# A change to a kernel

A Trainium2 kernel in Tile. Each change is traced through the code before it is run; then its result is given, and at the end why.

## The kernel

This version passes the check below. Lines that stand in the diff are not repeated here, as marked.

~~~python
from collections import deque
from contextlib import ExitStack
import numpy as np
import concourse.bass as bass
import concourse.tile as tile
from concourse import mybir
from concourse.masks import make_identity
from concourse._compat import with_exitstack
F32 = mybir.dt.float32
I32 = mybir.dt.int32
AF = mybir.ActivationFunctionType
OP = mybir.AluOpType
P = 128
LN_EPS = 1e-5
RMS_EPS = 1e-6
MIN_NORM = 1e-15
MAX_ARG = float(np.float32(1 - 1e-7))
MAX_NORM = 1.0 - 0.004
SERIES_BELOW = 0.25
BANKS = 8
class Buf:
    def __init__(self, make, slot=None, bank=False):
        self.make, self.slot, self.bank = make, slot, bank
        self.ap, self.uses, self.left = None, [], 0
    def __getitem__(self, i):
        return self.tile()[i]
    def tile(self):
        if self.ap is None:
            self.ap = self.make()
        return self.ap
class Op:
    __slots__ = ("eng", "us", "run", "stream", "n", "need", "then", "at", "bufs", "opens")
    def __init__(self, eng, us, run, stream, n):
        self.eng, self.us, self.run, self.stream, self.n = eng, us, run, stream, n
# ... lines 35 to 41 stand in the diff
        self.ops = []
        self.streams.append(self.ops)
    def op(self, eng, us, run, w=(), r=()):
        o = Op(eng, us, run, len(self.streams) - 1, len(self.ops))
        before = set()
        for accesses, writes in ((r, False), (w, True)):
            for a in accesses:
                b, part = a if isinstance(a, tuple) else (a, None)
                if not b.uses and b.slot is not None:
                    ring = self.slots.setdefault(b.slot[0], deque(maxlen=b.slot[1]))
                    if len(ring) == b.slot[1]:
                        before.update(u[0] for u in ring[0].uses)
                    ring.append(b)
                for u, p, wr in b.uses:
                    if (wr or writes) and (p is None or part is None or p == part):
                        before.add(u)
        before.discard(o)
        touched = set()
        for accesses, writes in ((r, False), (w, True)):
            for a in accesses:
                b, part = a if isinstance(a, tuple) else (a, None)
                if b.bank and not b.uses:
                    o.opens = b
                b.uses.append((o, part, writes))
                if b not in touched:
                    touched.add(b)
                    b.left += 1
        o.bufs = [b for b in touched if b.bank]
        o.need = len(before)
# ... lines 71 to 76 stand in the diff
        banks = [0.0] * BANKS
        left = sum(len(ops) for ops in self.streams)
        first = 0
        while left:
            best = None
            for s in range(first, min(first + 5, len(queues))):
                for e, q in queues[s].items():
                    opened = False
                    for i, o in zip(range(self.AHEAD[e]), q):
                        if o.opens is not None and (opened or not banks):
                            opened = True
                            continue
                        if o.opens is not None and o.need:
                            opened = True
                        if o.need:
                            continue
                        t = max(clock[e], o.at, banks[0] if o.opens is not None else 0.0)
                        if best is None or (t, s, o.n) < best[0]:
                            best = (t, s, o.n), o
            (t, s, _), o = best
            queues[s][o.eng].remove(o)
            o.run()
            end = t + o.us
            clock[o.eng] = end
            if o.opens is not None:
# ... lines 102 to 112 stand in the diff
                first += 1
@with_exitstack
def kernel_body(
    ctx: ExitStack,
    tc: tile.TileContext,
    x: bass.AP,
    adj: bass.AP,
    nodemask: bass.AP,
    w_msg: bass.AP,
    w_ih: bass.AP,
    w_hh: bass.AP,
    b_ih: bass.AP,
    b_hh: bass.AP,
    epsilon: bass.AP,
    w1: bass.AP,
    b1: bass.AP,
    rms_w: bass.AP,
    w2: bass.AP,
    b2: bass.AP,
    att_w: bass.AP,
    att_b: bass.AP,
    a_w: bass.AP,
    a_b: bass.AP,
    out: bass.AP,
):
    nc = tc.nc
    B, N, D = x.shape
    L = w_msg.shape[0]
    H = w1.shape[1]
    assert 2 * N == P and D == 2 * P and H % P == 0 and B % 8 == 0
    NB = 4
    G = 2 * NB
    R = NB * P
    KD = D // P
# ... lines 147 to 153 stand in the diff
    small = ctx.enter_context(tc.tile_pool(name="small", bufs=2))
    psum = ctx.enter_context(tc.tile_pool(name="psum", bufs=BANKS, space=bass.MemoryType.PSUM))
    flow = Flow()
    quads = [slice(t * N, (t + 1) * N) for t in range(2)]
    def fixed(shape, name):
# ... lines 159 to 171 stand in the diff
        flow.op("DVE", 0.16 + 0.0011 * n, run, w, r)
    def act(n, run, w, r):
        flow.op("ACT", 0.16 + 0.001 * n, run, w, r)
    def pool(us, run, w, r=()):
        flow.op("POOL", us, run, w, r)
# ... lines 177 to 183 stand in the diff
    def tiles_of(t):
        return t.rearrange("p (b n) -> p b n", n=P)
    def over(t, n):
        return t.unsqueeze(1).to_broadcast([P, n, t.shape[-1]])
# ... lines 188 to 204 stand in the diff
    ones = const.tile([P, 1], F32, name="ones")
    nc.vector.memset(ones, 1.0)
    p_half = const.tile([P, NB], F32, name="p_half")
    nc.vector.memset(p_half, 0.5)
    m_half = const.tile([P, NB], F32, name="m_half")
    nc.vector.memset(m_half, -0.5)
    load(0)
    def gate_w(name):
        return fixed([P, KD, D], name)
    a12, na22, w_hn = gate_w("a12"), gate_w("na22"), gate_w("w_hn")
    a11, s1, s2, s3, s4, w_in = ([gate_w(f"{n}_{l}") for l in range(L)] for n in ("a11", "s1", "s2", "s3", "s4", "w_in"))
    wattT = gate_w("wattT")
    NV = 3 * KD
    NC = 2 * NV + 2 * KH
# ... lines 219 to 226 stand in the diff
            vecs[at:at + n, :], v.rearrange("(c p) -> c p", p=P)), [(vecs, at)])
        at += n
# ... lines 229 to 246 stand in the diff
    ps_c = bank("ps_cols")
    turn(lambda: nc.tensor.transpose(ps_c[:, :NC], vecs.tile(), ident[:NC, :NC]), [ps_c], [vecs, ident])
    dve(32, lambda: nc.vector.tensor_copy(cols.tile(), ps_c[:, :NC]), [cols], [ps_c])
    ps_n = bank("ps_nm")
    turn(lambda: nc.tensor.transpose(ps_n[:, :NBLK], nmr.tile(), ident[:NBLK, :NBLK]), [ps_n], [nmr, ident])
    dve(32, lambda: nc.vector.tensor_copy(nm.tile(), ps_n[:, :NBLK]), [nm], [ps_n])
    def halves():
        nc.vector.tensor_add(half_b[:, :2 * KD], cols[:, :2 * KD], cols[:, NV:NV + 2 * KD])
        nc.vector.tensor_copy(half_b[:, 2 * KD:], cols[:, NV + 2 * KD:2 * NV])
        nc.vector.tensor_scalar(half_b.tile(), half_b.tile(), 0.5, None, OP.mult)
    dve(300, halves, [half_b], [cols])
    def turned(src, nf, out_of):
        for i in range((nf + 3) // 4):
            n = min(4, nf - 4 * i)
            for k in range(KD):
                ps = bank("ps_w")
                raw = raw_of[src.tensor.name, i]
                for c in range(n):
                    turn(lambda ps=ps, raw=raw, c=c, k=k: nc.tensor.transpose(
                        ps[:, c * P:(c + 1) * P], raw[:, c, k * P:(k + 1) * P], ident.tile()), [ps], [raw, ident])
                out_of(i, k, ps)
    def hh_out(i, k, ps):
        if i == 0:
            dve(256, lambda: nc.vector.tensor_copy(a12[:, k, :], ps[:, :D]), [(a12, k)], [ps])
# ... lines 271 to 277 stand in the diff
    turned(w_hh, 3 * KD, hh_out)
    turned(w_ih, 3 * KD, ih_out)
    for l in range(L):
        ps = bank("ps_wmT")
        for e in range(KD):
            for k in range(KD):
# ... lines 284 to 293 stand in the diff
                for e in range(KD):
                    pe(n, lambda ps=ps, wmT=wmT, e=e, k=k, i=i, n=n: matmul(
                        ps[:, :n], wmT[:, e, k * P:(k + 1) * P], wihT[e][:, i * 512:i * 512 + n], e, KD),
                        [ps], [wmT, (wihT[e], i)])
                for dst, at in (((a11[l], 0), (a21, D)) if i == 0 else ((w_in[l], 0),)):
                    act(256, lambda ps=ps, k=k, dst=dst, at=at: nc.scalar.copy(dst[:, k, :], ps[:, at:at + D]),
                        [(dst, k)], [ps])
        def sums(e, us, l=l, a21=a21):
            v = nc.vector if e == "DVE" else nc.gpsimd
            for o, x0, x1 in ((s1[l], a21, na22), (s2[l], s1[l], a11[l]), (s3[l], a11[l], a21), (s4[l], a12, s2[l])):
                flow.op(e, us, lambda o=o, x0=x0, x1=x1: v.tensor_sub(o.tile(), x0.tile(), x1.tile()), [o], [x0, x1])
        sums("DVE", 0.7) if l == 0 else sums("POOL", 1.04)
    load(1)
    w1s = fixed([P, KD, H], "w1s")
    flow.op("ACT", 0.1, lambda: nc.scalar.dma_start(w1s.tile(), w1.rearrange("(k p) h -> p k h", p=P)), [w1s])
    w2s = fixed([P, KH, D], "w2s")
    flow.op("ACT", 0.1, lambda: nc.scalar.dma_start(w2s.tile(), w2.rearrange("(k p) d -> p k d", p=P)), [w2s])
    turned(att_w, KD, lambda i, k, ps: dve(256, lambda: nc.vector.tensor_copy(wattT[:, k, :], ps[:, :D]),
                                           [(wattT, k)], [ps]))
    def everywhere(v, n, name):
        t = fixed([P, n], name)
        flow.op("POOL", 0.8, lambda: nc.gpsimd.dma_start(
            t.tile(), bass.AP(tensor=v.tensor, offset=v.offset, ap=[[0, P], [1, n]])), [t])
        return t
    eps_c = everywhere(epsilon, 1, "eps_c")
    b2_r = everywhere(b2, D, "b2_r")
    wb_r = everywhere(att_b, D, "wb_r")
    a_r = everywhere(a_w, 2 * D, "a_r")
    ab_c = everywhere(a_b, 1, "ab_c")
    def bih(i):
        return cols[:, i:i + 1]
    def b1c(c):
        return cols[:, 2 * NV + c:2 * NV + c + 1]
    def rmsc(c):
        return cols[:, 2 * NV + KH + c:2 * NV + KH + c + 1]
    junk_d = fixed([P, D], "junk_d")
    junk_a = fixed([P, D], "junk_a")
    def group(g):
        s = g % NF
# ... lines 333 to 342 stand in the diff
            ps = bank("ps_T")
            for j in range(2):
                for c in range(KD):
                    turn(lambda j=j, c=c: nc.tensor.transpose(
                        ps[:, c * HR + j * P:c * HR + (j + 1) * P], src[:, 2 * n + j, c * P:(c + 1) * P], ident.tile()),
                        [ps], [(src, 2 * n + j)])
            act(512, lambda: nc.scalar.copy(dst[:, :, half(n)], blocks_of(ps.tile())), [(dst, n)], [ps])
        def rows_of(src, n):
            ps = bank("ps_hr")
            for j in range(2):
                for c in range(KD):
                    turn(lambda j=j, c=c: nc.tensor.transpose(
                        ps[:, j * D + c * P:j * D + (c + 1) * P],
                        src[:, c, (2 * n + j) * P:(2 * n + j + 1) * P], ident.tile()), [ps], [(src, n)])
            return ps
        def aggregate(dst, src, b0, n):
            ps = bank("ps_agg")
            for j in range(2):
                for c in range(KD):
                    pe(128, lambda j=j, c=c: matmul(
                        ps[:, c * HR + j * P:c * HR + (j + 1) * P], src[:, b0 + j, c * P:(c + 1) * P],
                        ed[:, 2 * n + j, :], 0, 1), [ps], [(src, b0 + j), ed])
            act(512, lambda: nc.scalar.copy(dst[:, :, half(n)], blocks_of(ps.tile())), [(dst, n)], [ps])
        def product(ps, w, v, first, last, r):
            for c in range(KD):
                for k in range(KD):
                    pe(256, lambda c=c, k=k: nc.tensor.matmul(
# ... lines 370 to 376 stand in the diff
                dve(256, lambda b=b: nc.vector.bn_stats(st[:, b, :], y[:, b, :]), [(st, b)], [(y, b)])
# ... lines 378 to 384 stand in the diff
                    [(o, b)], [(y, b), mv, rstd])
            return o
# ... lines 387 to 418 stand in the diff
                return t[0][:, t[1] * KD:(t[1] + 1) * KD, :]
            def minus(o, x0, x1, r):
                pool(1.04, lambda: nc.gpsimd.tensor_sub(view(o), x0(), x1()), [o], r)
            def of(t, n):
                return lambda: t[:, :, half(n)]
            def k_of(t, n):
                return lambda k: t[:, k, half(n)]
            def k_view(t):
                return lambda k: t[0][:, t[1] * KD + k, :]
            minus(t1, of(a, 1), of(a, 0), [a])
            minus(t2, of(h, 1), lambda: view(t1), [(h, 1), t1])
            minus(t3, of(h, 1), of(a, 1), [(h, 1), (a, 1)])
            minus(t4, lambda: view(t2), of(h, 0), [t2, (h, 0)])
            hnb = u("y", f"hnb{l}", (P, KD, R))
            for c in range(KD):
                ps = bank("p_hn")
                for k in range(KD):
                    pe(512, lambda ps=ps, c=c, k=k, h=h: matmul(
                        ps.tile(), w_hn[:, k, c * P:(c + 1) * P], h[:, k, :], k, KD), [ps], [w_hn, h])
# ... lines 438 to 447 stand in the diff
                for c in range(KD):
# ... lines 449 to 492 stand in the diff
            for j in range(2):
# ... lines 494 to 525 stand in the diff
                dve(512, lambda sq=sq: nc.vector.tensor_add(sqs.tile(), sqs.tile(), sq.tile()), [sqs], [sqs, sq])
        ps = bank("ps_ss")
        for b in range(NB):
            pe(1, lambda ps=ps, b=b: matmul(ps[:, b:b + 1], sqs[:, b * P:(b + 1) * P], ones, 0, 1), [ps], [sqs])
        ms, rms = tiny("ms"), tiny("rms")
        dve(4, lambda ps=ps: nc.vector.tensor_scalar(ms.tile(), ps[:, :NB], 1.0 / H, RMS_EPS, OP.mult, OP.add),
            [ms], [ps])
        pool(1.04, lambda: nc.gpsimd.tensor_tensor(rms.tile(), ms.tile(), m_half, OP.pow), [rms], [ms])
        ps_r = bank("ps_rms")
# ... lines 535 to 552 stand in the diff
                b = 2 * h + j
                for k in range(KH):
                    pe(256, lambda ps=ps, b=b, j=j, k=k: matmul(
                        ps[:, j * D:(j + 1) * D], hid[k][0][:, hid[k][1], b * P:(b + 1) * P], w2s[:, k, :], k, KH),
                        [ps], [hid[k], w2s])
# ... lines 558 to 569 stand in the diff
        dve(4, lambda: nc.vector.tensor_scalar(xn.tile(), xn.tile(), MIN_NORM, None, OP.max), [xn], [xn])
        dve(4, lambda: nc.vector.reciprocal(rn.tile(), xn.tile()), [rn], [xn])
        dve(4, lambda: nc.vector.tensor_scalar(xn.tile(), xn.tile(), MAX_ARG, None, OP.min), [xn], [xn])
        dve(4, lambda: nc.vector.tensor_scalar(fac.tile(), xn.tile(), -1.0, 1.0, OP.mult, OP.add), [fac], [xn])
        dve(4, lambda: nc.vector.reciprocal(fac.tile(), fac.tile()), [fac], [fac])
        dve(4, lambda: nc.vector.scalar_tensor_tensor(fac.tile(), xn.tile(), 1.0, fac.tile(), OP.add, OP.mult),
            [fac], [xn, fac])
        act(2600, lambda: nc.scalar.activation(fac.tile(), fac.tile(), AF.Ln), [fac], [fac])
        def series():
            nc.vector.tensor_mul(n2.tile(), xn.tile(), xn.tile())
            nc.vector.tensor_scalar(ser.tile(), n2.tile(), 1.0 / 13.0, None, OP.mult)
            for q in (11, 9, 7, 5, 3):
                nc.vector.scalar_tensor_tensor(ser.tile(), ser.tile(), 1.0 / q, n2.tile(), OP.add, OP.mult)
            nc.vector.tensor_scalar(ser.tile(), ser.tile(), 1.0, None, OP.add)
            nc.vector.tensor_scalar(near.tile(), xn.tile(), SERIES_BELOW, None, OP.is_lt)
        dve(1250, series, [n2, ser, near], [xn])
# ... lines 586 to 592 stand in the diff
        us = tiny("ss")
        sup = [bank("ps_sup") for _ in range(NB // 2)]
        for h in range(NB // 2):
            for j in range(2):
                b = 2 * h + j
                pe(256, lambda b=b, j=j, ps=sup[h]: matmul(
                    ps[:, j * D:(j + 1) * D], adjT[:, b, :], tan[:, b, :], 0, 1), [sup[h]], [adjT, (tan, b)])
            for j in range(2):
# ... lines 601 to 607 stand in the diff
        act(64, lambda: nc.scalar.activation(th.tile(), unb.tile(), AF.Tanh), [th], [unb])
        def onto_ball():
            nc.vector.tensor_mul(th.tile(), th.tile(), urn.tile())
            nc.vector.tensor_mul(un.tile(), th.tile(), un.tile())
            nc.vector.tensor_scalar(un.tile(), un.tile(), MIN_NORM, None, OP.max)
            nc.vector.reciprocal(un.tile(), un.tile())
            nc.vector.tensor_scalar(un.tile(), un.tile(), MAX_NORM, 1.0, OP.mult, OP.min)
            nc.vector.tensor_mul(th.tile(), th.tile(), un.tile())
        dve(4, lambda: nc.vector.reciprocal(urn.tile(), unb.tile()), [urn], [unb])
        dve(800, onto_ball, [th, un], [th, un, urn])
        y2 = rows("y", "y2")
        for b in range(NB):
# ... lines 620 to 629 stand in the diff
            pool(0.11, lambda h=h: nc.gpsimd.memset(ho[h][:, :, D:D + 1], 1.0), [(ho[h], 1)])
            for j in range(2):
# ... lines 632 to 639 stand in the diff
                b = 2 * h + j
# ... lines 641 to 652 stand in the diff
                lg[q], tiles_of(ps_e.tile())[q, :, q], ef[q, 1, :].unsqueeze(2).to_broadcast([N, NB, N]), OP.add),
                [(lg, t)], [ps_e, ef])
        act(256, lambda: nc.scalar.activation(lg.tile(), lg.tile(), AF.Exp, bias=ab_c.tile()), [lg], [lg, ab_c])
        for t in range(2):
            q = quads[t]
            dve(256, lambda q=q: nc.vector.tensor_mul(ed[q, :, q], lg[q], adjT[q, :, q]), [(ed, t)], [lg, adjT])
        y3 = rows("y", "y3")
        rd = tiny("rd")
        for b in range(NB):
            ps = bank("ps_att")
            pe(257, lambda ps=ps, b=b: matmul(ps[:, :D + 1], ed[:, b, :], ho[b // 2][:, b % 2, :], 0, 1),
               [ps], [ed, ho[b // 2]])
            dve(4, lambda ps=ps, b=b: nc.vector.reciprocal(rd[:, b:b + 1], ps[:, D:D + 1]), [(rd, b)], [ps])
# ... lines 666 to 672 stand in the diff
        group(g)
    flow.issue()
_INS = ['x', 'adj', 'nodemask', 'L0_gnn_weight', 'L0_gnn_w_ih', 'L0_gnn_w_hh', 'L0_gnn_b_ih', 'L0_gnn_b_hh',
        'L1_gnn_epsilon', 'L1_gnn_W1', 'L1_gnn_b1', 'L1_gnn_rms_weight', 'L1_gnn_W2', 'L1_gnn_b2',
        'L3_gnn_W_w', 'L3_gnn_W_b', 'L3_gnn_a_w', 'L3_gnn_a_b']
_OUTS = [((128, 64, 256), 'float32')]
def kernel(**inputs):
    import numpy as _np
    import concourse.bacc as _bacc
    import concourse.tile as _tile
    from concourse import mybir as _mybir
    from concourse.bass_utils import run_bass_kernel_spmd as _run
    nc = _bacc.Bacc("TRN2", target_bir_lowering=False, num_devices=1)
    arrays, args = {}, []
    for name in _INS:
        a = _np.ascontiguousarray(inputs[name])
        if a.ndim == 0:
            a = a.reshape(1)
        arrays[f"in_{name}_dram"] = a
        args.append(nc.dram_tensor(f"in_{name}_dram", a.shape, _mybir.dt.from_np(a.dtype), kind="ExternalInput").ap())
    for i, (shape, dtype) in enumerate(_OUTS):
        dt = _mybir.dt.from_np(_np.dtype(dtype))
        args.append(nc.dram_tensor(f"out_{i}_dram", shape, dt, kind="ExternalOutput").ap())
    with _tile.TileContext(nc) as tc:
        kernel_body(tc, *args)
    r = _run(nc, [arrays], core_ids=[0])
    got = tuple(r.results[0][f"out_{i}_dram"] for i in range(len(_OUTS)))
    return got[0]
~~~

## The check

Each version is built for the chip and then run in the instruction-level simulator with its race detector on. The run must end, and the outputs must be finite and agree with the reference within bounds. A version can fail by a data race, a semaphore race, a deadlock, NaN or inf, wrong values, a read of memory that it has not written, or a refusal by the build. The simulator fills memory that was never written with NaN and refuses most reads of bytes that still belong to an earlier tile. Tile gives a tile its slot at its first write; tiles of one tag take their slots in the order in which the code first writes them, while other ready work may be reordered; a deadlock over slots is found when the kernel is built.

## Change 1, to the kernel above

~~~diff
--- before.py
+++ after.py
@@ -35,7 +35,7 @@
         self.need, self.then, self.at, self.bufs, self.opens = 0, [], 0.0, (), None
 class Flow:
     AHEAD = {"PE": 32, "DVE": 10, "ACT": 10, "POOL": 4, "SP": 2}
-    HOP = 0.15
+    HOPS = {"from PE": 0.3, "to PE": 0.4, "else": 0.2}
     def __init__(self):
         self.streams, self.slots = [], {}
     def stream(self):
@@ -71,6 +71,10 @@
         for u in before:
             u.then.append(o)
         self.ops.append(o)
+    def hop(self, e, to):
+        if e == to:
+            return 0.0
+        return self.HOPS["from PE" if e == "PE" else "to PE" if to == "PE" else "else"]
     def issue(self):
         clock = dict.fromkeys(self.AHEAD, 0.0)
         queues = [{e: deque(o for o in ops if o.eng == e) for e in clock} for ops in self.streams]
@@ -102,11 +106,11 @@
                 banks.pop(0)
             for u in o.then:
                 u.need -= 1
-                u.at = max(u.at, end + (self.HOP if u.eng != o.eng else 0.0))
+                u.at = max(u.at, end + self.hop(o.eng, u.eng))
             for b in o.bufs:
                 b.left -= 1
                 if not b.left:
-                    banks.append(end + self.HOP)
+                    banks.append(end + self.hop(o.eng, "PE"))
                     banks.sort()
             left -= 1
             while first < len(queues) and not any(queues[first].values()):
@@ -147,7 +151,7 @@
     KH = H // P
     NG = B // G
     NBLK = B // 2
-    NF = 2
+    NF = 3
     HR = R // 2
     const = ctx.enter_context(tc.tile_pool(name="const", bufs=1))
     work = ctx.enter_context(tc.tile_pool(name="work", bufs=1))
@@ -159,13 +163,15 @@
         return Buf(lambda: const.tile(shape, F32, name=name))
     def bank(name):
         return Buf(lambda: psum.tile([P, 512], F32, tag="bank", name=name), bank=True)
+    def bufs(tag):
+        return 2 if tag == "h" else 1
     def unit(tag, s, name, shape=(P, R), bufs=1):
         t = f"{tag}{s}"
         return Buf(lambda: work.tile(list(shape), F32, tag=t, name=name, bufs=bufs), slot=(t, bufs))
     def matmul(o, lhsT, rhs, k, nk):
         nc.tensor.matmul(o, lhsT, rhs, start=(k == 0), stop=(k == nk - 1))
     def pe(n, run, w, r):
-        flow.op("PE", {512: 0.86, 256: 0.44, 257: 0.46, 128: 0.33}.get(n, 0.3), run, w, r)
+        flow.op("PE", {512: 0.86, 256: 0.435, 257: 0.44, 128: 0.23}.get(n, 0.3), run, w, r)
     def turn(run, w, r):
         flow.op("PE", 0.11, run, w, r)
     def dve(n, run, w, r):
@@ -177,7 +183,6 @@
     x_rows = x.rearrange("(g b t) n d -> g (t n) b d", b=NB, t=2)
     out_rows = out.rearrange("(g b t) n d -> g (t n) b d", b=NB, t=2)
     adj_blocks = adj.rearrange("(g b t) i j -> g t i b j", b=NB, t=2)
-    a_raw = [fixed([P, NB, P], f"a_raw{s}") for s in range(NF)]
     edge = [fixed([P, NB, P], f"edge{s}") for s in range(NF)]
     def blocks_of(t):
         return t.rearrange("p (b d) -> p b d", d=D)
@@ -188,17 +193,16 @@
     loads = {}
     def load(g):
         s = g % NF
-        xt = unit("x", s, f"x_{g}", (P, NB, D))
+        xt = unit("B", s, f"x_{g}", (P, NB, D))
         flow.op("SP", 4.0, lambda: nc.sync.dma_start(xt.tile(), x_rows[g]), [xt])
         for t in range(2):
             q = quads[t]
-            flow.op("SP", 3.0, lambda q=q, t=t: nc.sync.dma_start(a_raw[s][q, :, q], adj_blocks[g, t]),
-                    [(a_raw[s], t)])
+            flow.op("SP", 3.0, lambda q=q, t=t: nc.sync.dma_start(edge[s][q, :, q], adj_blocks[g, t]),
+                    [(edge[s], t)])
         loads[g] = xt
     flow.stream()
     for s in range(NF):
-        for t in (a_raw[s], edge[s]):
-            flow.op("POOL", 0.5, lambda t=t: nc.gpsimd.memset(t.tile(), 0.0), [t])
+        flow.op("POOL", 0.5, lambda t=edge[s]: nc.gpsimd.memset(t.tile(), 0.0), [edge[s]])
     ident_t = const.tile([P, P], F32, name="ident")
     make_identity(nc, ident_t)
     ident = Buf(lambda: ident_t)
@@ -219,8 +223,8 @@
     cols = fixed([P, NC], "cols")
     half_b = fixed([P, NV], "half_b")
     nm = fixed([P, NBLK], "nm")
-    vecs = unit("d", NF - 1, "vecs", (NC, P), 2)
-    nmr = unit("d", NF - 1, "nmr", (NBLK, P), 2)
+    vecs = fixed([NC, P], "vecs")
+    nmr = fixed([NBLK, P], "nmr")
     at = 0
     for v, n in ((b_ih, NV), (b_hh, NV), (b1, KH), (rms_w, KH)):
         flow.op("POOL", 0.8, lambda v=v, n=n, at=at: nc.gpsimd.dma_start(
@@ -229,18 +233,18 @@
     flow.op("POOL", 2.0, lambda: nc.gpsimd.dma_start(nmr.tile(), nodemask.rearrange("(k t) n -> k (t n)", t=2)), [nmr])
     S = NF - 1
     raw_of = {}
-    for src, eng, tags in ((w_hh, "SP", ("hT", "hT")), (w_ih, "ACT", ("xn", "xn")), (att_w, "ACT", ("t",))):
+    for src, eng, tags in ((w_hh, "SP", ("h", "h")), (w_ih, "ACT", ("A", "B")), (att_w, "ACT", ("adjT",))):
         nf = src.shape[0] // P
         q = {"SP": nc.sync, "ACT": nc.scalar}[eng]
         for i, tag in enumerate(tags):
             n = min(4, nf - 4 * i)
-            raw = unit(tag, S, f"raw_{src.tensor.name}{i}", (P, n, D), 2)
+            raw = unit(tag, S, f"raw_{src.tensor.name}{i}", (P, n, D), bufs(tag))
             flow.op(eng, 3.0 if eng == "SP" else 0.1, lambda raw=raw, src=src, i=i, n=n, q=q: q.dma_start(
                 raw.tile(), src.rearrange("(c p) d -> p c d", p=P)[:, 4 * i:4 * i + n, :]), [raw])
             raw_of[src.tensor.name, i] = raw
     wms = []
     for l in range(L):
-        wm = unit(("s1", "U", "V", "Z", "R")[l], S, f"wm{l}", (P, KD, D))
+        wm = unit("UVZRU"[l], S - l // 4, f"wm{l}", (P, KD, D))
         flow.op("ACT", 0.1, lambda wm=wm, l=l: nc.scalar.dma_start(
             wm.tile(), w_msg[l].rearrange("(k p) e -> p k e", p=P)), [wm])
         wms.append(wm)
@@ -271,7 +275,7 @@
             dve(256, lambda: nc.vector.tensor_scalar(na22[:, k, :], ps[:, D:], -1.0, None, OP.mult), [(na22, k)], [ps])
         else:
             dve(256, lambda: nc.vector.tensor_copy(w_hn[:, k, :], ps[:, :D]), [(w_hn, k)], [ps])
-    wihT = [unit(("x", "y")[k], S, f"wihT{k}", (P, 3 * D)) for k in range(KD)]
+    wihT = [unit(("agg", "y")[k], S, f"wihT{k}", (P, 3 * D)) for k in range(KD)]
     def ih_out(i, k, ps):
         n = 512 if i == 0 else D
         act(n, lambda: nc.scalar.copy(wihT[k][:, i * 512:i * 512 + n], ps[:, :n]), [(wihT[k], i)], [ps])
@@ -284,10 +288,10 @@
                 turn(lambda ps=ps, e=e, k=k, l=l: nc.tensor.transpose(
                     ps[:, (e * KD + k) * P:(e * KD + k + 1) * P], wms[l][:, k, e * P:(e + 1) * P], ident.tile()),
                     [ps], [wms[l], ident])
-        wmT = unit("hr", S, f"wmT{l}", (P, KD, D), 2)
+        wmT = unit("h", S, f"wmT{l}", (P, KD, D), 2)
         dve(512, lambda ps=ps, wmT=wmT: nc.vector.tensor_copy(
             wmT.tile(), ps.tile().rearrange("p (e d) -> p e d", d=D)), [wmT], [ps])
-        a21 = unit("d", S, f"a21_{l}", (P, KD, D), 2)
+        a21 = unit("AB"[l % 2], S, f"a21_{l}", (P, KD, D))
         for k in range(KD):
             for i, n in ((0, 2 * D), (1, D)):
                 ps = bank("ps_wmih")
@@ -333,10 +337,10 @@
         def tiny(name, shape=(P, NB), dt=F32):
             t = f"{name}{s}"
             return Buf(lambda: small.tile(list(shape), dt, tag=t, name=f"{name}_{g}"), slot=(t, 2))
-        def u(tag, name, shape=(P, R), bufs=1):
-            return unit(tag, s, f"{name}_{g}", shape, bufs)
-        def rows(tag, name, bufs=1):
-            return u(tag, name, (P, NB, D), bufs)
+        def u(tag, name, shape=(P, R)):
+            return unit(tag, s, f"{name}_{g}", shape, bufs(tag))
+        def rows(tag, name):
+            return u(tag, name, (P, NB, D))
         def half(n):
             return slice(n * HR, (n + 1) * HR)
         def feats_of(dst, src, n):
@@ -370,7 +374,7 @@
                         ps[:, c * HR:(c + 1) * HR], w[:, k, c * P:(c + 1) * P], v(k),
                         start=first and c == k == 0, stop=last and c == k == KD - 1, skip_group_check=True),
                         [ps], [w, r])
-        def layer_norm(y, name):
+        def layer_norm(y, tag, name):
             st, mv = tiny("st", (P, NB, 6)), tiny("mv", (P, NB, 2))
             ve, rstd = tiny("ve"), tiny("rstd")
             for b in range(NB):
@@ -378,7 +382,7 @@
                 dve(4, lambda b=b: nc.vector.bn_aggr(mv[:, b, :], st[:, b, :]), [(mv, b)], [(st, b)])
             pool(0.23, lambda: nc.gpsimd.tensor_scalar(ve.tile(), mv[:, :, 1], LN_EPS, None, OP.add), [ve], [mv])
             pool(1.04, lambda: nc.gpsimd.tensor_tensor(rstd.tile(), ve.tile(), m_half, OP.pow), [rstd], [ve])
-            o = rows("xn", f"x_{name}", 2)
+            o = rows(tag, f"x_{name}")
             for b in range(NB):
                 dve(256, lambda b=b: nc.vector.tensor_scalar(
                     o[:, b, :], y[:, b, :], mv[:, b, 0:1], rstd[:, b:b + 1], OP.subtract, OP.mult),
@@ -387,32 +391,31 @@
         if g >= 2:
             load(g)
         xt = loads.pop(g)
-        araw, ed = a_raw[s], edge[s]
+        ed = edge[s]
+        ps = bank("ps_adjT")
+        for b in range(NB):
+            turn(lambda ps=ps, b=b: nc.tensor.transpose(ps[:, b * P:(b + 1) * P], ed[:, b, :], ident.tile()),
+                 [ps], [ed])
+        adjT = u("adjT", "adjT", (P, NB, P))
+        dve(512, lambda ps=ps: nc.vector.tensor_copy(adjT.tile(), tiles_of(ps.tile())), [adjT], [ps])
         for t in range(2):
             q = quads[t]
-            dve(128, lambda q=q: nc.vector.tensor_scalar(ed[q, :, q], araw[q, :, q], 0.0, None, OP.not_equal),
-                [(ed, t)], [(araw, t)])
-        ps = bank("ps_adjT")
-        for b in range(NB):
-            turn(lambda ps=ps, b=b: nc.tensor.transpose(ps[:, b * P:(b + 1) * P], araw[:, b, :], ident.tile()),
-                 [ps], [araw])
-        adjT = u("adjT", "adjT", (P, NB, P))
-        dve(512, lambda ps=ps: nc.vector.tensor_copy(adjT.tile(), tiles_of(ps.tile())), [adjT], [ps])
-        hT = u("hT", "hT", (P, KD, R), 2)
-        agg = u("agg", "agg", (P, KD, R))
+            dve(128, lambda q=q: nc.vector.tensor_scalar(ed[q, :, q], ed[q, :, q], 0.0, None, OP.not_equal),
+                [(ed, t)], [(ed, t)])
+        hT = u("h", "hT", (P, KD, R))
         for n in range(2):
             feats_of(hT, xt, n)
         def gated(l, h):
+            agg = u("agg", f"agg{l}", (P, KD, R))
+            hr = rows("B", f"hr{l}") if l else xt
             for n in range(2):
                 if l:
-                    hr = u("hr", f"hr{l}_{n}", (P, 2, D), 2)
                     ps = rows_of(h, n)
-                    act(512, lambda ps=ps, hr=hr: nc.scalar.copy(hr.tile(), blocks_of(ps.tile())), [hr], [ps])
-                    aggregate(agg, hr, 0, n)
-                else:
-                    aggregate(agg, xt, 2 * n, n)
-            hN = u("hT", f"hT{l}", (P, KD, R), 2)
-            tA, tB = (u("xn", f"t{i}_{l}", (P, 2 * KD, HR), 2) for i in "ab")
+                    act(512, lambda ps=ps, n=n: nc.scalar.copy(hr[:, 2 * n:2 * n + 2, :], blocks_of(ps.tile())),
+                        [(hr, 2 * n), (hr, 2 * n + 1)], [ps])
+                aggregate(agg, hr, 2 * n, n)
+            hN = u("h", f"hT{l}", (P, KD, R))
+            tA, tB = (u(i, f"t{i}_{l}", (P, 2 * KD, HR)) for i in "AB")
             t1, t2, t3, t4 = (tA, 0), (tA, 1), (tB, 0), (tB, 1)
             a = agg
             def view(t):
@@ -438,10 +441,9 @@
                 act(512, lambda ps=ps, c=c, hnb=hnb: nc.scalar.activation(
                     hnb[:, c, :], ps.tile(), AF.Identity, bias=half_b[:, 2 * KD + c:2 * KD + c + 1], scale=0.5),
                     [(hnb, c)], [ps, half_b])
-            p1, pu, pv, pw = bank("p_r1"), bank("p_u"), bank("p_v"), bank("p_w")
+            p1, pu, pv, pw, p4 = bank("p_r0"), bank("p_u"), bank("p_v"), bank("p_w"), bank("p_r1")
             p_in = [bank("p_in"), bank("p_in")]
-            u1, uu, uv, uz = (u(t, f"{t}_{l}", (P, KD, HR)) for t in ("s1", "U", "V", "Z"))
-            ur = u("R", f"R_{l}", (P, KD, HR))
+            uu, uw, uz, ur = (u(t, f"{t}_{l}", (P, KD, HR)) for t in "UVZR")
             def plus(o, ps, x):
                 dve(512, lambda: nc.vector.tensor_add(o.tile(), blocks_of(ps.tile()), x.tile()), [o], [ps, x])
             def tanh_half(o, src, i, r):
@@ -449,44 +451,49 @@
                     act(256, lambda c=c: nc.scalar.activation(
                         o[:, c, :], src(c), AF.Tanh, bias=half_b[:, i * KD + c:i * KD + c + 1], scale=0.5),
                         [(o, c)], [r, half_b])
-            def new_state(n, r_, z_):
-                t = u("t", f"t{l}_{n}", (P, KD, HR), 2)
-                d = u("d", f"d{l}_{n}", (P, KD, HR), 2)
+            def inplace(o):
+                return lambda c: o[:, c, :]
+            def new_n(n, t):
                 dve(512, lambda: nc.vector.scalar_tensor_tensor(
-                    t.tile(), r_.tile(), 1.0, hnb[:, :, half(n)], OP.add, OP.mult), [t], [r_, hnb])
+                    t.tile(), t.tile(), 1.0, hnb[:, :, half(n)], OP.add, OP.mult), [t], [t, hnb])
                 dve(512, lambda: nc.vector.tensor_add(t.tile(), blocks_of(p_in[n].tile()), t.tile()), [t], [t, p_in[n]])
                 for c in range(KD):
                     act(256, lambda c=c: nc.scalar.activation(t[:, c, :], t[:, c, :], AF.Tanh, bias=bih(2 * KD + c)),
                         [(t, c)], [(t, c), cols])
-                dve(512, lambda: nc.vector.tensor_sub(d.tile(), h[:, :, half(n)], t.tile()), [d], [(h, n), t])
+                dve(512, lambda: nc.vector.tensor_sub(hN[:, :, half(n)], h[:, :, half(n)], t.tile()), [(hN, n)], [(h, n), t])
+            def new_state(n, t, z):
                 dve(512, lambda: nc.vector.scalar_tensor_tensor(
-                    d.tile(), z_.tile(), 1.0, d.tile(), OP.add, OP.mult), [d], [d, z_])
+                    hN[:, :, half(n)], z.tile(), 1.0, hN[:, :, half(n)], OP.add, OP.mult), [(hN, n)], [(hN, n), z])
                 dve(512, lambda: nc.vector.scalar_tensor_tensor(
-                    hN[:, :, half(n)], d.tile(), 0.5, t.tile(), OP.mult, OP.add), [(hN, n)], [d, t])
+                    hN[:, :, half(n)], hN[:, :, half(n)], 0.5, t.tile(), OP.mult, OP.add), [(hN, n)], [(hN, n), t])
             product(p1, a11[l], k_of(a, 0), True, False, (a, 0))
-            act(512, lambda: nc.scalar.copy(u1.tile(), blocks_of(p1.tile())), [u1], [p1])
+            act(512, lambda: nc.scalar.copy(uu.tile(), blocks_of(p1.tile())), [uu], [p1])
             product(p_in[0], w_in[l], k_of(a, 0), True, True, (a, 0))
             product(p1, a12, k_of(h, 0), False, True, (h, 0))
             tanh_half(ur, lambda c: p1[:, c * HR:(c + 1) * HR], 0, p1)
+            new_n(0, ur)
             product(pu, s2[l], k_view(t2), True, True, t2)
-            plus(uu, pu, u1)
+            plus(uu, pu, uu)
+            product(pw, s1[l], k_view(t1), True, True, t1)
+            plus(uw, pw, uu)
             product(pv, s3[l], k_view(t3), True, False, t3)
-            plus(uv, pv, uu)
+            plus(uz, pv, uw)
+            product(p4, s4[l], k_of(h, 1), True, True, (h, 1))
+            plus(uw, p4, uw)
+            tanh_half(uw, inplace(uw), 0, uw)
+            tanh_half(uz, inplace(uz), 1, uz)
             product(p_in[1], w_in[l], k_of(a, 1), True, True, (a, 1))
+            new_n(1, uw)
             product(pv, na22, k_view(t4), False, True, t4)
-            plus(uz, pv, uu)
-            tanh_half(uz, lambda c: uz[:, c, :], 1, uz)
-            new_state(0, ur, uz)
-            product(pw, s1[l], k_view(t1), True, False, t1)
-            plus(uv, pw, uv)
-            product(pw, s4[l], k_of(h, 1), False, True, (h, 1))
-            plus(uu, pw, uu)
-            tanh_half(uu, lambda c: uu[:, c, :], 0, uu)
-            tanh_half(uv, lambda c: uv[:, c, :], 1, uv)
-            new_state(1, uu, uv)
+            plus(uu, pv, uu)
+            tanh_half(uu, inplace(uu), 1, uu)
+            new_state(1, uw, uz)
+            new_state(0, ur, uu)
             return hN
         for l in range(L):
             hT = gated(l, hT)
+        xr = rows("agg", "xr")
+        flow.op("SP", 4.0, lambda: nc.sync.dma_start(xr.tile(), x_rows[g]), [xr])
         y0 = rows("y", "y0")
         for n in range(2):
             ps = rows_of(hT, n)
@@ -494,32 +501,33 @@
                 b = 2 * n + j
                 blk = g * NB + b
                 dve(256, lambda ps=ps, b=b, j=j, blk=blk: nc.vector.scalar_tensor_tensor(
-                    y0[:, b, :], ps[:, j * D:(j + 1) * D], nm[:, blk:blk + 1], xt[:, b, :], OP.mult, OP.add),
-                    [(y0, b)], [ps, xt, nm])
+                    y0[:, b, :], ps[:, j * D:(j + 1) * D], nm[:, blk:blk + 1], xr[:, b, :], OP.mult, OP.add),
+                    [(y0, b)], [ps, xr, nm])
         for t in range(2):
             q = quads[t]
             dve(256, lambda q=q: nc.vector.scalar_tensor_tensor(
                 ed[q, :, q], ident[q, q].unsqueeze(1).to_broadcast([N, NB, N]), eps_c[q], adjT[q, :, q],
                 OP.mult, OP.add), [(ed, t)], [eps_c, adjT])
-        x1 = layer_norm(y0, "n0")
+        x1 = layer_norm(y0, "A", "n0")
+        aggm = u("agg", "aggm", (P, KD, R))
         for n in range(2):
-            aggregate(agg, x1, 2 * n, n)
+            aggregate(aggm, x1, 2 * n, n)
+        xb = rows("y", "xb")
+        pool(2.35, lambda: nc.gpsimd.tensor_tensor(xb.tile(), x1.tile(), over(b2_r.tile(), NB), OP.add), [xb], [x1, b2_r])
         hid = []
-        for i in range(KH // 4):
-            t = u("hT", f"hid{i}", (P, KD, R), 2)
+        for i, tag in enumerate(("h", "h", "B", "A")):
+            t = u(tag, f"hid{i}", (P, KD, R))
             hid += [(t, 0), (t, 1)]
-        for tag in ("hr", "t"):
-            hid += [(u(tag, f"hid_{tag}{i}", (P, 1, R), 2), 0) for i in range(2)]
         sqs = u("U", "sqs")
         for c in range(KH):
             ps = bank("ps_hid")
             for k in range(KD):
                 pe(512, lambda ps=ps, k=k, c=c: matmul(
-                    ps.tile(), w1s[:, k, c * P:(c + 1) * P], agg[:, k, :], k, KD), [ps], [w1s, agg])
+                    ps.tile(), w1s[:, k, c * P:(c + 1) * P], aggm[:, k, :], k, KD), [ps], [w1s, aggm])
             hc = hid[c]
             act(512, lambda ps=ps, hc=hc, c=c: nc.scalar.activation(
                 hc[0][:, hc[1], :], ps.tile(), AF.Identity, bias=b1c(c)), [hc], [ps, cols])
-            sq = u("d", f"sq{c}", bufs=2) if c else sqs
+            sq = u("ZR"[c % 2], f"sq{c}") if c else sqs
             pool(1.04, lambda hc=hc, sq=sq: nc.gpsimd.tensor_mul(sq.tile(), hc[0][:, hc[1], :], hc[0][:, hc[1], :]),
                  [sq], [hc])
             if c:
@@ -535,18 +543,16 @@
         for b in range(NB):
             turn(lambda b=b: nc.tensor.transpose(
                 ps_r[:, b * P:(b + 1) * P], rms[:, b:b + 1].to_broadcast([P, P]), ident.tile()), [ps_r], [rms])
-        xb = rows("x", "xb")
-        pool(2.35, lambda: nc.gpsimd.tensor_tensor(xb.tile(), x1.tile(), over(b2_r.tile(), NB), OP.add), [xb], [x1, b2_r])
         for c in range(KH):
             hc = hid[c]
             dve(512, lambda hc=hc, c=c: nc.vector.scalar_tensor_tensor(
                 hc[0][:, hc[1], :], hc[0][:, hc[1], :], rmsc(c), ps_r.tile(), OP.mult, OP.mult), [hc], [hc, ps_r, cols])
-            th = u(("s1", "V", "Z")[c % 3], f"th{c}")
+            th = u("VZR"[c % 3], f"th{c}")
             act(512, lambda hc=hc, th=th: nc.scalar.activation(th.tile(), hc[0][:, hc[1], :], AF.Tanh, scale=0.5),
                 [th], [hc])
             dve(512, lambda hc=hc, th=th: nc.vector.scalar_tensor_tensor(
                 hc[0][:, hc[1], :], th.tile(), 1.0, hc[0][:, hc[1], :], OP.add, OP.mult), [hc], [hc, th])
-        y1 = rows("y", "y1")
+        y1 = xb
         for h in range(NB // 2):
             ps = bank("ps_o1")
             for j in range(2):
@@ -558,12 +564,12 @@
             for j in range(2):
                 b = 2 * h + j
                 dve(256, lambda ps=ps, b=b, j=j: nc.vector.scalar_tensor_tensor(
-                    y1[:, b, :], ps[:, j * D:(j + 1) * D], 0.5, xb[:, b, :], OP.mult, OP.add), [(y1, b)], [ps, xb])
-        x2 = layer_norm(y1, "n1")
+                    y1[:, b, :], ps[:, j * D:(j + 1) * D], 0.5, xb[:, b, :], OP.mult, OP.add), [(y1, b)], [ps, (xb, b)])
+        x2 = layer_norm(y1, "A", "n1")
         ss = tiny("ss")
         for b in range(NB):
             act(450, lambda b=b: nc.scalar.activation(junk_a.tile(), x2[:, b, :], AF.Square, accum_out=ss[:, b:b + 1]),
-                [(ss, b), junk_a], [(x2, b)])
+                [(ss, b)], [(x2, b)])
         xn, rn, fac, n2, ser = (tiny(t) for t in ("n", "rn", "fac", "n2", "ser"))
         near = tiny("near", dt=I32)
         pool(1.04, lambda: nc.gpsimd.tensor_tensor(xn.tile(), ss.tile(), p_half, OP.pow), [xn], [ss])
@@ -586,7 +592,7 @@
         dve(4, lambda: nc.vector.scalar_tensor_tensor(fac.tile(), fac.tile(), 0.5, rn.tile(), OP.mult, OP.mult),
             [fac], [fac, rn])
         dve(4, lambda: nc.vector.copy_predicated(fac.tile(), near.tile(), ser.tile()), [fac], [fac, near, ser])
-        tan = rows("x", "tan")
+        tan = rows("B", "tan")
         for b in range(NB):
             dve(200, lambda b=b: nc.vector.tensor_scalar(tan[:, b, :], x2[:, b, :], fac[:, b:b + 1], None, OP.mult),
                 [(tan, b)], [(x2, b), fac])
@@ -601,7 +607,7 @@
                 b = 2 * h + j
                 act(450, lambda b=b, j=j, ps=sup[h]: nc.scalar.activation(
                     junk_a.tile(), ps[:, j * D:(j + 1) * D], AF.Square, accum_out=us[:, b:b + 1]),
-                    [(us, b), junk_a], [sup[h]])
+                    [(us, b)], [sup[h]])
         un, unb, th, urn = tiny("n"), tiny("n2"), tiny("th"), tiny("rn")
         pool(1.04, lambda: nc.gpsimd.tensor_tensor(un.tile(), us.tile(), p_half, OP.pow), [un], [us])
         dve(4, lambda: nc.vector.tensor_scalar(unb.tile(), un.tile(), MIN_NORM, None, OP.max), [unb], [un])
@@ -620,10 +626,11 @@
             dve(256, lambda b=b, ps=sup[b // 2]: nc.vector.scalar_tensor_tensor(
                 y2[:, b, :], ps[:, (b % 2) * D:(b % 2 + 1) * D], th[:, b:b + 1], x2[:, b, :], OP.mult, OP.add),
                 [(y2, b)], [sup[b // 2], th, (x2, b)])
-        x3 = layer_norm(y2, "n2")
+        x3 = layer_norm(y2, "B", "n2")
+        x3T = u("agg", "x3T", (P, KD, R))
         for n in range(2):
-            feats_of(agg, x3, n)
-        ho = [u("hT", f"ho{h}", (P, 2, D + 1), 2) for h in range(NB // 2)]
+            feats_of(x3T, x3, n)
+        ho = [u("h", f"ho{h}", (P, 2, D + 1)) for h in range(NB // 2)]
         ef = tiny("ef", (P, 2, NB))
         for h in range(NB // 2):
             ps = bank("ps_a")
@@ -632,8 +639,8 @@
                 b = 2 * h + j
                 for k in range(KD):
                     pe(256, lambda ps=ps, b=b, j=j, k=k: matmul(
-                        ps[:, j * D:(j + 1) * D], agg[:, k, b * P:(b + 1) * P], wattT[:, k, :], k, KD),
-                        [ps], [(agg, h), wattT])
+                        ps[:, j * D:(j + 1) * D], x3T[:, k, b * P:(b + 1) * P], wattT[:, k, :], k, KD),
+                        [ps], [(x3T, h), wattT])
             dve(512, lambda ps=ps, h=h: nc.vector.tensor_tensor(
                 ho[h][:, :, :D], blocks_of(ps.tile()), over(wb_r.tile(), 2), OP.add), [(ho[h], 0)], [ps, wb_r])
             for j in range(2):
@@ -641,12 +648,12 @@
                 for i in range(2):
                     dve(330, lambda b=b, i=i, h=h, j=j: nc.vector.scalar_tensor_tensor(
                         junk_d.tile(), ho[h][:, j, :D], 1.0, a_r[:, i * D:(i + 1) * D],
-                        OP.mult, OP.mult, accum_out=ef[:, i, b:b + 1]), [(ef, (i, b)), junk_d], [(ho[h], 0), a_r])
+                        OP.mult, OP.mult, accum_out=ef[:, i, b:b + 1]), [(ef, (i, b))], [(ho[h], 0), a_r])
         ps_e = bank("ps_e")
         for b in range(NB):
             turn(lambda b=b: nc.tensor.transpose(
                 ps_e[:, b * P:(b + 1) * P], ef[:, 0, b:b + 1].to_broadcast([P, P]), ident.tile()), [ps_e], [ef])
-        lg = u("s1", "lg", (P, NB, N))
+        lg = u("U", "lg", (P, NB, N))
         for t in range(2):
             q = quads[t]
             dve(256, lambda q=q: nc.vector.tensor_tensor(
@@ -666,7 +673,7 @@
             dve(256, lambda ps=ps, b=b: nc.vector.scalar_tensor_tensor(
                 y3[:, b, :], ps[:, :D], rd[:, b:b + 1], x3[:, b, :], OP.mult, OP.add),
                 [(y3, b)], [ps, (rd, b), (x3, b)])
-        o = layer_norm(y3, "n3")
+        o = layer_norm(y3, "A", "n3")
         flow.op("SP", 0.1, lambda: nc.sync.dma_start(out_rows[g], o.tile()), (), [o])
     for g in range(NG):
         flow.stream()
~~~

### Trace

1. Hunks in order.
- `HOP` becomes `HOPS` and `hop()`; `pe` costs change. These are estimates in `Flow` only.
- `NF` goes from 2 to 3, so `S = 2`; `bufs(tag)` is 2 for "h", else 1.
- `a_raw` is removed; adjacency lands in `edge[s]`; `xt` moves to tag B.
- `vecs` and `nmr` become const tiles.
- Setup retags: w_hh to h2, h2; w_ih to A2, B2; att_w to adjT2; `wm` to "UVZRU"; `wihT` to agg2, y2; `wmT` to h2; `a21` to A2/B2.
- Group: transpose of `ed`, then in-place `not_equal`; `agg` per layer; `hr` in B.
- `gated` is rewritten with bank `p4` and tiles U, V, Z, R.
- `xr` reloads x; `aggm`, `xb`, `hid`, `sq`, `th`, `y1 = xb`, `tan`, `x3T`, `lg` and `layer_norm` outputs are retagged; junk tiles leave the write lists.

2. SBUF, KiB per partition, one s.
- Before: x4, hT8, agg4, xn8, hr4, y4, s1/U/V/Z/R 10, t4, d4, adjT2 = 52, twice 104, plus `a_raw` and `edge` 8: 112.
- After: B4, h 2×4, agg4, A4, y4, U/V/Z/R 8, adjT2 = 34. `ho` is 2056 B and `wihT` 3 KiB, both under 4 KiB. The att raw is (P,2,256), 2 KiB. Three times 34 is 102, `edge` 6, `vecs` and `nmr` 1: 109.
- `small` grows by half, about 25 tiny tags of two slots, roughly 2 KiB. The total stays near 111 against 112, so space closes.

3. How `Flow` treats a slot. At first use, a new Buf waits on every use of `ring[0]` registered so far. A deadlock needs a use of the old tile registered in or after the op that first writes the new one. Each tag is walked for that.

4. Setup rings.
- h2: raw_hh0, raw_hh1, then `wmT0` follows raw_hh0, whose readers were registered in `turned(w_hh...)`. `wmT1` follows raw_hh1 and `wmT2` follows `wmT0`.
- A2: raw_ih0, `a21_0`, `a21_2`; the readers in `sums` are registered before the next one. B2 is alike.
- `wm` for l=0..3 is U2, V2, Z2, R2; l=4 gives U1, a separate tag. The value of L is not printed.
- `load(0)` and `load(1)` take B0 and B1, apart from B2. Group 2 loads after the setup is registered.

5. `edge`. The memset of the whole tile is registered before `load(0)`, so the off-diagonal blocks are zero. The transposes read `[ed]`; `not_equal` writes `(ed, t)` after them by write-after-read. `adjT` therefore holds raw adjacency as before. Later writes touch only `ed[q, :, q]`. `load(g)` for g≥3 is registered inside `group(g)`, after all uses by g−3, and waits on them. The removed `a_raw` took only its own waits away.

6. B ring in `gated`. l=0: `xt`, read by `feats_of` and `aggregate`, then `tB` first written by `minus(t3...)`, after them. `y0` now reads `xr`, so `xt` has no later reader. l=1: `hr1` follows `tB0`, whose last reader is `product(pv, na22, t4)`. `aggregate(agg, hr, 2n, n)` reads parts `2n`, `2n+1`, exactly those the ScalarE copy writes. `tB1` comes after both aggregates. The lambda closes over `hr`, assigned once per call.

7. h ring, two slots: `hT`, `hN0`, then `hN1` follows `hT`, all of whose reads lie in layer 0. `h` and `hN` are always in different slots. After the loop `hid0` follows the older state and `hid1` follows the final `hT`, read by `rows_of` earlier. `ho0` and `ho1` come after the w2 matmuls.

8. Arithmetic. Write P1=a11·a0, U=s2·t2, V=s3·t3, W=s1·t1, N=na22·t4, Q=s4·h1.
- Old: r0=P1+a12·h0; z0=V+N+U+P1; z1=W+V+U+P1; r1=W+Q+U+P1.
- New: `uu`=U+P1; `uw`=W+U+P1; `uz`=V+`uw`, which is z1; `uw`+=Q, which is r1; `uu`=(V+N)+U+P1, which is z0.
- `plus(uz, pv, uw)` is registered before `plus(uw, p4, uw)`, and before the accumulating `pv` product, so it reads the partial sum and the earlier `uw`. The Trainium skill, PSUM — Partial Sum Buffer, says that the hardware allows a synchronised read in mid-group.
- `new_n(0, ur)` leaves n0 in `ur` and h−n in `hN`; `new_state(0, ur, uu)` forms 0.5·(z+1)·(h−n)+n. `new_state(1, uw, uz)` pairs r1 with z1. Both match the old formula.
- `hN` half 0 and half 1 are each written by `tensor_sub` before the in-place reads. `hnb` is written before `new_n`.

9. PSUM. Banks are taken from the list of 8 at the opening op and returned after the last registered use. Can three streams hold all banks and block? Within a stream, PE opens in order unless `o.need` is zero for both. A held bank's release often needs no further bank: `p1`, `pu`, `pw`, `p4` end in ScalarE or VectorE reads.
- `pv` stays open until N, a non-opening product. Ahead of it in the PE queue stand `p4` and `p_in[1]`, 8 ops, inside `AHEAD` of 32. With `banks` empty the opening op is skipped; its three followers have `need`, and N proceeds. Then `plus(uu, pv, uu)` sits within the VectorE window: ahead are `plus(uw)`, and three `new_n(1)` ops, under 10. So `pv` frees.
- `sup` holds two banks, and `ps_r` needs none further. Bank tiles are created in emission order after the previous holder's last use was emitted, so Tile's eight slots can always be met. `p4` and `pw` now each carry a complete group with `start` on the first matmul.

10. Middle section.
- agg ring: `agg{L-1}`, `xr` (DMA waits on the last agg readers), `aggm` after `y0`, then `x3T` after the w1 matmuls.
- y ring: `hnb`, `y0`, `xb`; `y0` is last read in `layer_norm`. `y1 = xb` is an in-place operation per b, then `y2`, `y3`.
- A ring: `x1`, then `hid3`, first written at c=6. The readers of `x1` are `aggregate` and the `xb` add, which was moved above the loop for this. `x2` follows `hid3` after the w2 matmuls, and `o` follows the `y2` reads of `x2`. The `tA` of group g+3 waits on the store, listed as a read of `o`.
- `hid` has 8 entries; the old code gave 2·(KH//4)+4, which equals KH at KH=8. Consistent.
- B ring: `hid2`, `tan`, `x3`; `tan` is last read by the `sup` matmuls before `x3`.
- `sq` alternates R, Z for c=1..7, each read by the add before the next of that tag. `th` cycles V, Z, R. `lg` follows `sqs`, last read in `ps_ss`.

11. Junk tiles. `Flow` no longer chains the writes, but `junk_a.tile()` and `junk_d.tile()` are still operands, and Tile tracks write-after-write from the operands of the emitted instructions. `junk_a` is written only by ScalarE, `junk_d` only by VectorE, and neither is read. Each `accum_out` column stays tracked.

12. Weighing. No slot cycle, unwritten read or changed value was found, and space shrinks slightly. The riskiest new access is the in-place `not_equal` on `ed` after the transposes, closed by the lists `[ps], [ed]` and `[(ed, t)]`. Next is the A slot handed to `hid3`, closed by the moved `xb` line. The remaining doubt is a stall in the `Flow.issue` windows with three streams. The forecast is a pass.

Verdict before the run: it passes the check (chance of passing: 80 in 100).

### Result

The version passed the check. It also gave the right result on a Trainium2 chip.

## Why change 1 passed

A near version failed with a data race:

~~~text
RaceCondition: Single-core race (core 0)
WRITE(aggm_0_1263) without proper synchronization with prior op READ(x3T_0_1273) which is PE instruction #511, but this WRITE is only synchronized with PE instructions through #502.
Prior Instruction I-1274 :  PE Matmult wait:S[DMAHW6_49]>=32 out=[dt.float32@ps_hid_1272_set:[[512, 128], [1, 512]]] in=[dt.float32@x3T_0_1273_set:[[1024, 128], [1, 512]], dt.float32@w1s_349_set:[[2048, 128], [1, 128]]] start_tensor_calc=True stop_tensor_calc=False tile_size=(128, 128) tile_position=(0, 0) 
[cut]
~~~

From that version to this one:

~~~diff
--- before.py
+++ after.py
@@ -510,7 +510,7 @@
                 OP.mult, OP.add), [(ed, t)], [eps_c, adjT])
         x1 = layer_norm(y0, "A", "n0")
-        agg = u("agg", "aggm", (P, KD, R))
+        aggm = u("agg", "aggm", (P, KD, R))
         for n in range(2):
-            aggregate(agg, x1, 2 * n, n)
+            aggregate(aggm, x1, 2 * n, n)
         xb = rows("y", "xb")
         pool(2.35, lambda: nc.gpsimd.tensor_tensor(xb.tile(), x1.tile(), over(b2_r.tile(), NB), OP.add), [xb], [x1, b2_r])
@@ -524,5 +524,5 @@
             for k in range(KD):
                 pe(512, lambda ps=ps, k=k, c=c: matmul(
-                    ps.tile(), w1s[:, k, c * P:(c + 1) * P], agg[:, k, :], k, KD), [ps], [w1s, agg])
+                    ps.tile(), w1s[:, k, c * P:(c + 1) * P], aggm[:, k, :], k, KD), [ps], [w1s, aggm])
             hc = hid[c]
             act(512, lambda ps=ps, hc=hc, c=c: nc.scalar.activation(
@@ -628,7 +628,7 @@
                 [(y2, b)], [sup[b // 2], th, (x2, b)])
         x3 = layer_norm(y2, "B", "n2")
-        agg = u("agg", "x3T", (P, KD, R))
+        x3T = u("agg", "x3T", (P, KD, R))
         for n in range(2):
-            feats_of(agg, x3, n)
+            feats_of(x3T, x3, n)
         ho = [u("h", f"ho{h}", (P, 2, D + 1)) for h in range(NB // 2)]
         ef = tiny("ef", (P, 2, NB))
@@ -640,6 +640,6 @@
                 for k in range(KD):
                     pe(256, lambda ps=ps, b=b, j=j, k=k: matmul(
-                        ps[:, j * D:(j + 1) * D], agg[:, k, b * P:(b + 1) * P], wattT[:, k, :], k, KD),
-                        [ps], [(agg, h), wattT])
+                        ps[:, j * D:(j + 1) * D], x3T[:, k, b * P:(b + 1) * P], wattT[:, k, :], k, KD),
+                        [ps], [(x3T, h), wattT])
             dve(512, lambda ps=ps, h=h: nc.vector.tensor_tensor(
                 ho[h][:, :, :D], blocks_of(ps.tile()), over(wb_r.tile(), 2), OP.add), [(ho[h], 0)], [ps, wb_r])
~~~

`Flow.op` stores each `run` lambda, and `flow.issue()` calls it only after every `group(g)` has finished. A name that a lambda takes from the scope of `group` then has its last binding, while the lists `w` and `r` were evaluated at registration. This rule comes from the code.

The change splits one `agg` tile into several of tag "agg". It holds because of `aggm = u("agg", "aggm", (P, KD, R))` and `x3T = u("agg", "x3T", (P, KD, R))`. Each name is bound once, so `aggm[:, k, :]` in the w1 matmul is the tile listed in `[w1s, aggm]`. `aggregate` and `feats_of` take the tile as `dst`, which is safe.

The near version bound `agg` twice. Its w1 lambda binds only `ps`, `k` and `c`, so it read the later tile: the message shows `I-1274` writing `ps_hid_1272` from `x3T_0_1273` and `w1s_349`. That tile shares the single "agg" slot with `aggm_0_1263`, and the write to `aggm`, likely a ScalarE copy in `aggregate`, was ordered only through PE #502 against a read at #511. On a chip that matmul could read the slot before the write to `aggm` has landed (not run). In the old kernel `agg` was bound once per group, which protected the same lambda.

The trace in hindsight. Steps 6 to 10 carried the forecast, by walking the slot rings and the rewritten gate sums. The trace tested late binding only for `hr` (step 6), never for `aggm` or `x3T`, and step 12 ranked other accesses as riskiest.

Step 7, "come after the w2 matmuls", holds by `Flow`'s ring. Step 2's "about 25 tiny tags" is false: 16 are printed, which only lowers the total. Step 8's "pairs r1 with z1" is wrong as written: after `new_n(1, uw)` the tile `uw` holds n1, so `new_state(1, uw, uz)` pairs n1 with z1, which matches the old formula. Step 9's counts hold: 8 ops stand ahead in the PE queue, and each opening op has three followers. Step 4 left L unknown; step 10 inferred KH=8. The run settles step 12's doubt about a stall in `Flow.issue` with three streams.

To carry over. Where ops are recorded as lambdas and run later, and a change splits one tile into several, check that every tile name a lambda reads has the intended tile as its last binding in its scope or is passed as an argument. Where the dependency list names a tile for an access, the tile touched at run time must be that one.
